# A change to a kernel

A Trainium2 kernel in raw Bass. Each change is traced through the code before it is run; then its result is given, and at the end why.

## The inputs

From the reference program:

~~~python
kernel_name = 'mk_flamingo_gated_d1_seqx_r8_662c69'
~~~

The reference program's inputs, by name, type and shape:

~~~text
x: float32 [16, 128, 256]
ctx_2048: float32 [16, 128, 256]
g_xattn: float32 [1]
g_ffn: float32 [1]
L0_xattn_Wq: float32 [256, 256]
L0_xattn_bq: float32 [256]
L0_xattn_Wkv: float32 [256, 512]
L0_xattn_bkv: float32 [512]
L0_xattn_Wp: float32 [256, 256]
L0_xattn_bp: float32 [256]
L0_ffn_router_w: float32 [32, 256]
L0_ffn_expert_bias: float32 [32]
L0_ffn_gate_w: float32 [32, 128, 256]
L0_ffn_up_w: float32 [32, 128, 256]
L0_ffn_down_w: float32 [32, 256, 128]
L0_ffn_shared_gate_w: float32 [128, 256]
L0_ffn_shared_up_w: float32 [128, 256]
L0_ffn_shared_down_w: float32 [256, 128]
~~~

## The kernel

This version passes the check below. Parts that the changes do not touch are left out, as marked.

~~~python
from contextlib import ExitStack
import numpy as np
import concourse.bass as bass
from concourse import mybir
ALU = mybir.AluOpType
ACT = mybir.ActivationFunctionType
AX = mybir.AxisListType
F32 = mybir.dt.float32
BF16 = mybir.dt.bfloat16
F16 = mybir.dt.float16
U8 = mybir.dt.uint8
U16 = mybir.dt.uint16
I32 = mybir.dt.int32
U32 = mybir.dt.uint32
P = 128
ROUND = 1.5 * 2.0 ** 23
OFFSET = 1024.0
BIG = float(2 ** 17)
SENT = -3.0e38
LN255 = float(np.log(np.float64(255.0)))
class Queue:
    def __init__(self, eng):
        self.eng, self.passed = eng, {}
    def wait_ge(self, sem, value):
        if value > self.passed.get(id(sem), 0):
            self.passed[id(sem)] = value
            self.eng.wait_ge(sem, value)
class Steps:
    def __init__(self, queue, sem):
        self.queue, self.sem, self.n = queue, sem, 0
    def __call__(self, ins):
        ins.then_inc(self.sem, 1)
        self.n += 1
        self.queue.wait_ge(self.sem, self.n)
class Slots:
    def __init__(self):
        self.n = 0
    def upto(self, n):
        while self.n < n:
            self.n += 1
            yield
def build(nc, io):
    T, D = io["x"].shape
    H, HD = 16, D // 16
    E, K = io["router_wT"].shape[1], 4
    I = io["experts"].shape[1] // (E + 1) // (3 * D // P)
    NT, C = T // P, D // P
    PAIRS = H // 2
    REGION = T + P
    NTILE = (T * K - E) // P + E
    FE = 2 * C * I + D
    U = NT * H
    LAST = NT - 1
    with ExitStack() as ctx:
        scopes = [ctx]
        def sb(name, shape, dt=F32):
            return scopes[-1].enter_context(nc.sbuf_tensor(name, shape, dt))
        def sem(name):
            return ctx.enter_context(nc.semaphore(name))
# ... lines 60 to 68 left out
        before = sb("before", [P, P], BF16)
# ... lines 70 to 85 left out
        ident_b = sb("ident_b", [P, P], BF16)
        gates = sb("gates", [P, 2])
        banks = ctx.enter_context(nc.psum_tensor("banks", [P, 8, 512], F32))
        arena = sb("arena", [P, (NT * H * P + PAIRS * T + NT * D) // 2])
        Q_END, K_END = NT * H * P, NT * H * P + PAIRS * T
        arena_b = arena[:].bitcast(BF16)
        qT = arena_b[:, 0:Q_END].rearrange("p (t h q) -> p t h q", t=NT, h=H)
        kT = arena_b[:, Q_END:K_END].rearrange("p (c t) -> p c t", c=PAIRS)
        v_int = arena_b[:, K_END:K_END + NT * D].rearrange("p (n d) -> p n d", n=NT)
        W = arena[:, 0:(E + 1) * FE].rearrange("p (e f) -> p e f", e=E + 1)
        v_corr = sb("v_corr", [P, NT // 2, D], F16)
        minus_offset = sb("minus_offset", [P, P], F16)
        sq = sb("sq", [P, NT, H])
        neg_sq = sb("neg_sq", [P, NT, H])
        scopes.append(ExitStack())
        wq = sb("wq", [P, C, D])
        wkv = sb("wkv", [P, C, 2 * D])
# ... lines 103 to 105 left out
        vTi = qT[:, NT - 2:NT].rearrange("p t h q -> p t (h q)")
# ... lines 107 to 120 left out
        sk = sb("sk", [P, 2, 2, H])
        vmax = sb("vmax", [P, C])
        sv = sb("sv", [P, C])
        rv = sb("rv", [P, C])
        ones_b = sb("ones_b", [P, 2], BF16)
        scopes.pop().close()
        NB, NW, MR = 4, 3, 8
        words = sb("words", [P, NW, T], U16)
        pT = sb("pT", [P, NB, NT, P], F16)
        hmax = sb("hmax", [P, MR, 4])
        umax = sb("umax", [P, MR])
        nb_t = sb("nb_t", [P, MR])
        nbias = sb("nbias", [P, MR])
        psums = sb("psums", [P, NT, H, 2])
        norm = sb("norm", [P, NT, H])
        heads_out = xn
        bytes_of = words[:].bitcast(U8).rearrange("p b (t two) -> p b t two", two=2)
        word_f16 = words[:].bitcast(F16)
        hT_t = sb("hT_t", [P, C, P])
        stat = sb("stat", [P, 6])
        mean_var = sb("mean_var", [P, 2])
        small = sb("small", [P, 8])
        logit = sb("logit", [P, E])
        relu = sb("relu", [P, E])
# ... lines 145 to 149 left out
        mask_b = sb("mask_b", [P, E], BF16)
        R, NY, NX, NXT, NG = 4, 3, 4, 3, 8
        room = words[:].rearrange("p b t -> p (b t)").bitcast(F32)
        gu = room[:, 0:R * 2 * P].rearrange("p (r f) -> p r f", r=R)
        th = room[:, R * 2 * P:R * 3 * P].rearrange("p (r f) -> p r f", r=R)
        hid = room[:, R * 3 * P:R * 4 * P].rearrange("p (r f) -> p r f", r=R)
        y_sb = room[:, R * 4 * P:R * 4 * P + NY * D].rearrange("p (r f) -> p r f", r=NY)
        hidT = arena[:, (E + 1) * FE:(E + 1) * FE + R * P].rearrange("p (r f) -> p r f", r=R)
        room2 = pT[:].rearrange("p b n t -> p (b n t)").bitcast(F32)
        xg = room2[:, 0:NX * D].rearrange("p (r f) -> p r f", r=NX)
        xgT = room2[:, NX * D:(NX + NXT) * D].rearrange("p (r c t) -> p r c t", r=NXT, c=C)
        moved_f = room2[:, (NX + NXT) * D:(NX + NXT) * D + NT * K * E]
        moved = moved_f.rearrange("p (n k e) -> p n k e", n=NT, k=K)
# ... lines 163 to 189 left out
        def bank(k):
            return banks[:, k, :]
# ... lines 192 to 203 left out
        vsum_mm, vsum_read, vsum_done = sem("vsum_mm"), sem("vsum_read"), sem("vsum_done")
        wp_scaled, q_ready, words_filled, ones_b_made = sem("wp_scaled"), sem("q_ready"), sem("words_filled"), sem("ones_b_made")
        q_zero2 = sem("q_zero2")
        max_mm, max_out, max_unit, bias_half, bias_out = sem("max_mm"), sem("max_out"), sem("max_unit"), sem("bias_half"), sem("bias_out")
        exp_mm, exp_out, heads_mm = sem("exp_mm"), sem("exp_out"), sem("heads_mm")
        p_turned = [sem(f"p_turned{n}") for n in range(NB)]
        total_out, inverse_out, scale_out, heads_out_ok = sem("total_out"), sem("inverse_out"), sem("scale_out"), sem("heads_out_ok")
        fillers = sem("fillers")
        heads_turned, hT_out, attn_mm = sem("heads_turned"), sem("hT_out"), sem("attn_mm")
        mean_out, half_bits1, rstd_out, x2_normed = sem("mean_out"), sem("half_bits1"), sem("rstd_out"), sem("x2_normed")
        x2_turned, x2T_out, logit_mm, logit_out = sem("x2_turned"), sem("x2T_out"), sem("logit_mm"), sem("logit_out")
        relu_out, minus_abs, exp_small, plus_two, inverse2 = sem("relu_out"), sem("minus_abs"), sem("exp_small"), sem("plus_two"), sem("inverse2")
        soft_out, half_bits2, choose_out, top_out, top4_out = sem("soft_out"), sem("half_bits2"), sem("choose_out"), sem("top_out"), sem("top4_out")
# ... lines 217 to 229 left out
        yg_in = [sem(f"yg_in{n}") for n in range(NG)]
        row_added, out_st = sem("row_added"), sem("out_st")
        pe, dve, act, pool, sp = (Queue(e) for e in (nc.tensor, nc.vector, nc.scalar, nc.gpsimd, nc.sync))
        vstep, pstep = Steps(dve, dve_step), Steps(pool, pool_step)
        ITEMS = [("k", g) for g in range(NT // 2)] + [("q", g) for g in range(NT // 2)]
        NI = len(ITEMS)
        LAG_X, LAG_V = 3, 6
        EARLY = 6
        TILES = [("shared", t) for t in range(EARLY)] + [("expert", g) for g in range(NTILE)] + \
                [("shared", t) for t in range(EARLY, NT)]
        LAGS = 7
        ADD_BEHIND = 3
        def item_bank(n):
            return (n + 2) % 4
        def item_out_of_act(n, m):
            return 2 * n + m + 1 if n < NI // 2 else NI + 3 * (n - NI // 2) + 2 + m
        def tiles_until(j, kind):
            return sum(k == kind for k, _ in TILES[:max(j, 0)])
        def tensor_turn_x():
            for g in range(NT // 2):
                k = g % 2
                pe.wait_ge(ident_made, 3)
                pe.wait_ge(x_normed, 2 * g + 2)
                pe.wait_ge(xT_out, g - 1)
                for c in range(C):
                    for n in range(2):
                        ins = nc.tensor.transpose(bank(k)[:, (2 * c + n) * P:(2 * c + n + 1) * P],
                                                  xn[:, 2 * g + n, c * P:(c + 1) * P], ident[:])
                ins.then_inc(x_turned, 1)
        def tensor_project(n):
            what, g = ITEMS[n]
            k = item_bank(n)
            row, w, src = (1, wkv, cT) if what == "k" else (0, wq, xT)
            pe.wait_ge(w_in, 64)
            pe.wait_ge(ones_made, 1)
            if what == "k":
                pe.wait_ge(ctx_in, 16)
            else:
                pe.wait_ge(xT_out, g + 1)
            if k < 2 and n < 4:
                pe.wait_ge(xT_out, NT // 2 - 1 + k)
            pe.wait_ge(item_read, n - 3)
            for m in range(2):
                o = bank(k)[:, m * D:(m + 1) * D]
                for c in range(C):
                    nc.tensor.matmul(o, src[:, c, (2 * g + m) * P:(2 * g + m + 1) * P], w[:, c, 0:D], start=(c == 0), stop=False)
                ins = nc.tensor.matmul(o, ones[:], rows[:, row * D:(row + 1) * D], start=False, stop=True)
            ins.then_inc(item_mm, 1)
        def tensor_project_v():
            for c in range(C):
                for t in range(T // 512):
                    n = c * (T // 512) + t
                    k = 6 + t % 2
                    pe.wait_ge(gate_out, 2)
                    pe.wait_ge(v_out, n - 1)
                    for d in range(C):
                        ins = nc.tensor.matmul(bank(k), wkv[:, d, D + c * P:D + (c + 1) * P],
                                               cT[:, d, t * 512:(t + 1) * 512], start=(d == 0), stop=(d == C - 1))
                    ins.then_inc(v_mm, 1)
        def tensor_turn_v(g):
            pe.wait_ge(v_rounded, 1)
            pe.wait_ge(v_int_out, g - 1)
            tb = bank(6 + g % 2).bitcast(BF16)
            for n in range(4):
                for c in range(C):
                    ins = nc.tensor.transpose(tb[:, (2 * n + c) * P:(2 * n + c + 1) * P],
                                              vTi[:, c, (4 * g + n) * P:(4 * g + n + 1) * P], ident_b[:])
            ins.then_inc(v_turned, 1)
        def tensor_sum_v(g):
            k = 6 + g % 2
            pe.wait_ge(ones_b_made, 1)
            pe.wait_ge(v_int_out, NT // 4)
            pe.wait_ge(vsum_read, g - 1)
            for n in range(4):
                ins = nc.tensor.matmul(bank(k)[0:2, (n // 2) * D:(n // 2 + 1) * D], ones_b[:], v_int[:, 4 * g + n, :],
                                       start=(n % 2 == 0), stop=(n % 2 == 1))
            ins.then_inc(vsum_mm, 1)
        def tensor_turn_item(n):
            for m in range(2):
                pe.wait_ge(item_cut, n + 1)
                if n > 0:
                    pe.wait_ge(item_out_act, item_out_of_act(n - 1, m))
                if m == 1:
                    pe.wait_ge(item_out_dve, n - NI // 2)
                tb = bank(4 + m).bitcast(BF16)
                for pair in range(PAIRS):
                    ins = nc.tensor.transpose(tb[:, pair * P:(pair + 1) * P],
                                              q4[:, n % 2, m, 2 * pair:2 * pair + 2, :, :].rearrange("p h s d -> p (h s d)"),
                                              ident_b[:])
                ins.then_inc(item_turned, 1)
        def tensor_setup():
# ... lines 321 to 323 left out
            nc.tensor.matmul(bank(6)[:, 0:2], ones[:], rows[:, 3 * D:3 * D + 2], start=True, stop=True)
            nc.tensor.matmul(bank(6)[:, 2:2 + E], ones[:], eb[:], start=True, stop=True).then_inc(gate_mm, 1)
            for n in range(2):
                tensor_project(n)
            tensor_turn_x()
            tensor_project_v()
            for n in range(NI):
                if n + 2 < NI:
                    tensor_project(n + 2)
                if 2 <= n < 2 + NT // 4:
                    tensor_turn_v(n - 2)
                if 2 + NT // 4 <= n < 2 + NT // 2:
                    tensor_sum_v(n - 2 - NT // 4)
                if n > 0:
                    tensor_turn_item(n - 1)
            tensor_turn_item(NI - 1)
        def score(out, u, k0):
            t, h = divmod(u, H)
            return nc.tensor.matmul(out, qT[:, t, h, :], kT[:, h // 2, k0:k0 + 512], start=True, stop=True)
        def tensor_scores_max(u, m):
            j = 4 * u + m
            pe.wait_ge(max_out, j - 1)
            score(bank(j % 2), u, m * 512).then_inc(max_mm, 1)
        def tensor_scores_exp(u, half):
            j = 2 * u + half
            pe.wait_ge(exp_out, j - 1)
            for m in range(2):
                ins = score(bank(3 + 2 * (j % 2) + m), u, (2 * half + m) * 512)
            ins.then_inc(exp_mm, 1)
        def tensor_heads(u, half):
            t, h = divmod(u, H)
            cols = slice(h * HD, (h + 1) * HD)
            pe.wait_ge(p_turned[u % NB], 16 * (u // NB + 1))
            pe.wait_ge(heads_out_ok, t)
            for kt in range(half * NT // 2, (half + 1) * NT // 2):
                ins = nc.tensor.matmul(bank(7)[:, cols], pT[:, u % NB, kt, :], v_int[:, kt, cols],
                                       start=(kt == 0), stop=(kt == NT - 1))
                if kt % 2 == 0:
                    nc.tensor.matmul(bank(7)[:, cols], minus_offset[:], v_corr[:, kt // 2, cols], start=False, stop=False)
            if half == 1:
                ins.then_inc(heads_mm, 1)
        def tensor_after(t):
            s, ts = Slots(), slice(t * P, (t + 1) * P)
            yield from s.upto(2)
            pe.wait_ge(heads_out_ok, t + 1)
            pe.wait_ge(logit_out, t)
            for c in range(C):
                ins = nc.tensor.transpose(half_a[:, c * P:(c + 1) * P], heads_out[:, t, c * P:(c + 1) * P], ident[:])
            ins.then_inc(heads_turned, 1)
            yield from s.upto(6)
            pe.wait_ge(hT_out, t + 1)
            pe.wait_ge(wp_scaled, 1)
            nc.tensor.matmul(half_a, hT_t[:, 0, :], wp[:, 0, :], start=True, stop=False)
            yield from s.upto(7)
            nc.tensor.matmul(half_a, hT_t[:, 1, :], wp[:, 1, :], start=False, stop=False)
            yield from s.upto(8)
            nc.tensor.matmul(half_a, ones[:], rows[:, 2 * D:3 * D], start=False, stop=True).then_inc(attn_mm, 1)
            yield from s.upto(28)
            pe.wait_ge(x2_normed, t + 1)
            for c in range(C):
                ins = nc.tensor.transpose(half_a[:, c * P:(c + 1) * P], xn[:, t, c * P:(c + 1) * P], ident[:])
            ins.then_inc(x2_turned, 1)
            yield from s.upto(32)
            pe.wait_ge(x2T_out, t + 1)
            for c in range(C):
                ins = nc.tensor.matmul(half_a[:, 0:E], x2T[:, c, ts], wr[:, c, :], start=(c == 0), stop=(c == C - 1))
            ins.then_inc(logit_mm, 1)
            yield from s.upto(72)
            if t < LAST:
                pe.wait_ge(mask_out, t + 1)
            else:
                pe.wait_ge(mask_out, LAST)
                pe.wait_ge(mask_last, 1)
            pe.wait_ge(keys_raw, t)
            nc.tensor.matmul(half_b[:, 0:E], before[:], mask_b[:], start=True, stop=False)
            nc.tensor.matmul(half_b[:, 0:E], ones_sq[:], load[:], start=False, stop=True).then_inc(rank_mm, 1)
        def tensor_attention():
            pe.wait_ge(item_out_act, item_out_of_act(NI - 1, 1))
            pe.wait_ge(item_out_dve, NI // 2)
            pe.wait_ge(vsum_done, NT // 4)
            pe.wait_ge(iota_made, 8)
            after = []
            def slot():
                for a in after[::-1]:
                    next(a, None)
            for i in range(U + LAG_V):
                a, v = i - LAG_X, i - LAG_V
                for half in range(2):
                    if i < U:
                        tensor_scores_max(i, 2 * half)
                    if 0 <= a < U:
                        tensor_scores_exp(a, half)
                    slot()
                    if i < U:
                        tensor_scores_max(i, 2 * half + 1)
                    if v >= 0:
                        tensor_heads(v, half)
                    if half == 0:
                        slot()
                if v >= 0 and v % H == H - 1:
                    after = after[-1:] + [tensor_after(v // H)]
                slot()
            return slot
        def tensor_experts(slot):
            pe.wait_ge(max_out, 4 * U)
            pe.wait_ge(exp_out, 2 * U)
            for n in range(NB):
                pe.wait_ge(p_turned[n], 16 * (U // NB))
            pe.wait_ge(heads_out_ok, NT)
            expert_of = {}
            def turn_rows(j):
                kind, g = TILES[j]
                if kind != "expert":
                    return
                pe.wait_ge(xg_in[g % NX], 16 * (g // NX + 1))
                pe.wait_ge(t_copy, g - 1)
                for c in range(C):
                    ins = nc.tensor.transpose(bank(j % 2)[:, c * P:(c + 1) * P], xg[:, g % NX, c * P:(c + 1) * P], ident[:])
                ins.then_inc(t_turn, 1)
            def turn_hidden(j):
                pe.wait_ge(t_hid, j + 1)
                pe.wait_ge(t_hcopy, j - 1)
                nc.tensor.transpose(bank(4 + j % 2)[:, 0:P], hid[:, j % R, :], ident[:]).then_inc(t_hturn, 1)
            def gate_up(j):
                kind, t = TILES[j]
# ... lines 449 to 459 left out
            def name_expert(j):
                kind, g = TILES[j]
                if kind == "shared":
                    pe.wait_ge(expert_in[0], 16)
                    expert_of[j] = 0
                else:
                    pe.wait_ge(expert_in[0], 16 * ((E + 2) // 2))
                    pe.wait_ge(expert_in[1], 16 * ((E + 1) // 2))
                    pe.wait_ge(expert_out, 1)
                    expert_of[j] = nc.tensor.value_load(expert_i[0:1, g:g + 1], min_val=1, max_val=E)
            def down(j):
                kind, g = TILES[j]
                pe.wait_ge(t_hcopy, j + 1)
                pe.wait_ge(t_out, tiles_until(j - 1, "expert"))
                pe.wait_ge(t_shared, tiles_until(j - 1, "shared"))
                w = W[:, bass.ds(expert_of.pop(j), 1), 2 * C * I:FE].rearrange("p o f -> p (o f)")
                nc.tensor.matmul(bank(6 + j % 2)[:, 0:D], hidT[:, j % R, :], w, start=True, stop=True).then_inc(t_down, 1)
            def tiles(start, stop, beside):
                for i in range(start, stop + LAGS - 1):
                    for lag, part in ((0, turn_rows), (5, turn_hidden), (2, gate_up), (1, name_expert), (6, down)):
                        if start <= i - lag < stop:
                            part(i - lag)
                    beside()
            def slots():
                for _ in range(12):
                    slot()
# ... lines 486 to 514 left out
        def vector_quantise(n):
            what, g = ITEMS[n]
            b = n % 2
            x = quant[b]
            ps = bank(item_bank(n)).rearrange("p (n h d) -> p n h d", n=2, h=H)
            s = sk[:, b] if what == "k" else sq[:, 2 * g:2 * g + 2, :]
            scale = 1.0 if what == "k" else 0.25
            dve.wait_ge(item_mm, n + 1)
            dve.wait_ge(item_cut, n - 1)
            vstep(nc.vector.tensor_reduce(amax[:], ps, AX.X, ALU.max, apply_absolute_value=True))
            vstep(nc.vector.tensor_scalar(s, amax[:], scale / 127.0, 1e-8, ALU.mult, ALU.max))
            vstep(nc.vector.reciprocal(rec[:], s))
            if scale != 1.0:
                vstep(nc.vector.tensor_scalar(rec[:], rec[:], scale, None, ALU.mult))
            nc.vector.tensor_tensor(x, ps, rec[:].unsqueeze(3).broadcast_to([P, 2, H, HD]), ALU.mult).then_inc(item_read, 1)
            dve.wait_ge(item_read, n + 1)
            vstep(nc.vector.tensor_scalar(x, x, 127.0, -127.0, ALU.min, ALU.max))
            if what == "q":
                dve.wait_ge(item_turned, 2 * (n - 1))
                x = q4[:, b, :, :, 0, :]
            nc.vector.tensor_scalar(x, quant[b], ROUND, ROUND, ALU.add, ALU.subtract).then_inc(item_whole, 1)
        def vector_quantise_v():
            dve.wait_ge(v_out, C * T // 512)
            vstep(nc.vector.tensor_reduce(vmax[:], vT, AX.X, ALU.max, apply_absolute_value=True))
            vstep(nc.vector.tensor_scalar(sv[:], vmax[:], 1.0 / 127.0, 1e-8, ALU.mult, ALU.max))
            vstep(nc.vector.reciprocal(rv[:], sv[:]))
            for c in range(C):
                ins = nc.vector.tensor_scalar(vT[:, c, :], vT[:, c, :], rv[:, c:c + 1], 127.0, ALU.mult, ALU.min)
            vstep(ins)
            vstep(nc.vector.tensor_scalar(vT, vT, -127.0, ROUND, ALU.max, ALU.add))
            dve.wait_ge(zero_made, 1)
            nc.vector.tensor_scalar(vTi, vT, ROUND, None, ALU.subtract).then_inc(v_rounded, 1)
            dve.wait_ge(late_in, 48)
            for c in range(C):
                ins = nc.vector.tensor_scalar(wp[:, c, :], wp[:, c, :], sv[:, c:c + 1], None, ALU.mult)
            ins.then_inc(wp_scaled, 1)
        def vector_sum_v(g):
            sums = bank(6 + g % 2)[0:2, :]
            dve.wait_ge(ident_made, 3)
            dve.wait_ge(zero_made, 2)
            dve.wait_ge(slots_zero, 16)
            dve.wait_ge(vsum_mm, g + 1)
            vstep(nc.vector.tensor_copy(vs_hi, sums))
            nc.vector.tensor_tensor(vs_lo, sums, vs_hi, ALU.subtract).then_inc(vsum_read, 1)
            dve.wait_ge(vsum_read, g + 1)
            vstep(nc.vector.tensor_scalar(vs_lo, vs_lo, ident[0:2, 1:2], None, ALU.mult))
            nc.vector.scalar_tensor_tensor(out=v_corr[0:2, 2 * g:2 * g + 2, :].rearrange("p n d -> p (n d)"),
                                           in0=vs_hi, scalar=ident[0:2, 0:1], in1=vs_lo,
                                           op0=ALU.mult, op1=ALU.add).then_inc(vsum_done, 1)
            dve.wait_ge(vsum_done, g + 1)
        def vector_turn_item(n):
            what, g = ITEMS[n]
            if what == "q":
                dve.wait_ge(item_turned, 2 * n + 2)
                dve.wait_ge(q_zero2, 1)
                nc.vector.tensor_copy(qT[64:P, 2 * g + 1, 1:H:2, :],
                                      bank(5).bitcast(BF16).rearrange("p (c t) -> p c t", c=PAIRS)[64:P]).then_inc(item_out_dve, 1)
        def vector_setup():
            vstep(nc.vector.memset(q4[:], 0.0))
            nc.vector.memset(ones_b[:], 1.0).then_inc(ones_b_made, 1)
            vector_layer_norm()
            for n in range(NI):
                vector_quantise(n)
                if n == 1:
                    vector_quantise_v()
                if 2 + NT // 4 <= n < 2 + NT // 2:
                    vector_sum_v(n - 2 - NT // 4)
                if n > 0:
                    vector_turn_item(n - 1)
            vector_turn_item(NI - 1)
            dve.wait_ge(item_whole, NI)
            nc.vector.tensor_scalar(neg_sq[:], sq[:], -1.0, None, ALU.mult).then_inc(q_ready, 1)
        def vector_max(u, m):
            j = 4 * u + m
            dve.wait_ge(max_mm, j + 1)
            dve.wait_ge(bias_out, u // 2 - MR // 2 + 1)
            nc.vector.tensor_reduce(hmax[:, u % MR, m:m + 1], bank(j % 2), AX.X, ALU.max).then_inc(max_out, 1)
        def vector_max_units(u):
            two = slice(u % MR, u % MR + 2)
            dve.wait_ge(max_out, 4 * u + 8)
            nc.vector.tensor_reduce(umax[:, two], hmax[:, two, :], AX.X, ALU.max).then_inc(max_unit, 1)
        def vector_inverse(t):
            n = norm[:, t, :]
            dve.wait_ge(total_out, t + 1)
            nc.vector.reciprocal(n, n).then_inc(inverse_out, 1)
        def vector_norm(t):
            dve.wait_ge(scale_out, t + 1)
            dve.wait_ge(heads_mm, t * H + H)
            nc.vector.tensor_tensor(heads_out[:, t, :].rearrange("p (h d) -> p h d", h=H),
                                    bank(7)[:, 0:D].rearrange("p (h d) -> p h d", h=H),
                                    norm[:, t, :].unsqueeze(2).broadcast_to([P, H, HD]), ALU.mult).then_inc(heads_out_ok, 1)
        def newton(alu, step, x, y, t1):
            step(alu.tensor_tensor(t1, y, y, ALU.mult))
            step(alu.tensor_tensor(t1, t1, x, ALU.mult))
            yield
            step(alu.tensor_scalar(t1, t1, -0.5, 1.5, ALU.mult, ALU.add))
            step(alu.tensor_tensor(y, y, t1, ALU.mult))
            yield
        def first_root(alu, step, y):
            step(alu.tensor_scalar(y.bitcast(I32), y.bitcast(I32), -1.0, float(0x5f3759df), ALU.mult, ALU.add))
# ... lines 615 to 740 left out
            def slot():
                for a in after[::-1]:
                    next(a, None)
# ... lines 744 to 827 left out
            yield
            nc.vector.tensor_reduce(share[:], moved, AX.X, ALU.add).then_inc(share_out, 1)
            dve.wait_ge(share_out, 1)
        def vector_experts(slot):
            dve.wait_ge(exp_out, 2 * U)
            for n in range(NB):
                dve.wait_ge(p_turned[n], 16 * (U // NB))
            dve.wait_ge(heads_mm, U)
            vstep(nc.vector.tensor_scalar(half_gate[:], gates[:, 1:2], 0.5, None, ALU.mult))
            def hidden_copy(j):
                dve.wait_ge(t_hturn, j + 1)
                dve.wait_ge(t_down, j - R + 1)
                nc.vector.tensor_copy(hidT[:, j % R, :], bank(4 + j % 2)[:, 0:P]).then_inc(t_hcopy, 1)
            def clip(j):
                b = (0 if j < EARLY else 2) + j % 2
                dve.wait_ge(t_gu, j + 1)
                dve.wait_ge(t_tanh, j - R + 1)
                dve.wait_ge(t_hid, j - R + 1)
                nc.vector.tensor_scalar(gu[:, j % R, :], bank(b)[:, 0:2 * I], 7.0, -7.0, ALU.min, ALU.max).then_inc(t_clip, 1)
            def hidden(j):
                q = j % R
                dve.wait_ge(t_tanh, j + 1)
                dve.wait_ge(t_hturn, j - R + 1)
                nc.vector.scalar_tensor_tensor(out=hid[:, q, :], in0=th[:, q, :], scalar=1.0, in1=gu[:, q, 0:I],
                                               op0=ALU.add, op1=ALU.mult).then_inc(t_gate, 1)
                dve.wait_ge(t_gate, j + 1)
                nc.vector.tensor_tensor(hid[:, q, :], hid[:, q, :], gu[:, q, I:2 * I], ALU.mult).then_inc(t_hid, 1)
            def shared_add(j):
                kind, t = TILES[j]
                if kind == "shared":
                    dve.wait_ge(t_down, j + 1)
                    nc.vector.scalar_tensor_tensor(out=x_sb[:, t, :], in0=bank(6 + j % 2)[:, 0:D], scalar=half_gate[:],
                                                   in1=x_sb[:, t, :], op0=ALU.mult, op1=ALU.add).then_inc(t_shared, 1)
            def add_row(m):
                t, k = divmod(m, K)
                dve.wait_ge(yg_in[m % NG], 16 * (m // NG + 1))
                dve.wait_ge(row_added, m)
                dve.wait_ge(t_shared, t + 1)
                nc.vector.scalar_tensor_tensor(out=x_sb[:, t, :], in0=yg[:, m % NG, :], scalar=share[:, t, k:k + 1],
                                               in1=x_sb[:, t, :], op0=ALU.mult, op1=ALU.add).then_inc(row_added, 1)
            def tiles(start, stop, beside):
                for i in range(start, stop + LAGS - 1):
                    for lag, part in ((5, hidden_copy), (2, clip), (3, hidden), (6, shared_add)):
                        if start <= i - lag < stop:
                            part(i - lag)
                    beside(i)
            def slots(i):
                for _ in range(12):
                    slot()
            tiles(0, EARLY, slots)
            vector_find_tiles()
            places, added = vector_places(), [0]
            stored_from = EARLY + NTILE - 1 + LAGS - 1
            def beside(i):
                next(places, None)
                if i >= stored_from:
                    added[0] += 2
                    for m in range(max(added[0] - 2 - ADD_BEHIND, 0), max(added[0] - ADD_BEHIND, 0)):
                        add_row(m)
            tiles(EARLY, len(TILES), beside)
            for m in range(max(added[0] - ADD_BEHIND, 0), NT * K):
                add_row(m)
        def scalar_loads():
            nc.scalar.dma_start(cT[:], io["ctxT"].rearrange("(c p) t -> p c t", p=P)).then_inc(ctx_in, 16)
            nc.scalar.dma_start(wp[:], io["wp"].rearrange("(c p) d -> p c d", p=P)).then_inc(late_in, 16)
            nc.scalar.dma_start(wr[:], io["router_wT"].rearrange("(c p) e -> p c e", p=P)).then_inc(late_in, 16)
            nc.scalar.dma_start(eb[:], io["expert_bias"]).then_inc(late_in, 16)
        def scalar_fill(n):
            what, g = ITEMS[n]
            b = n % 2
            if what == "k":
                hi, mid = q4[:, b, :, :, 0, :], q4[:, b, :, :, 1, :]
                act.wait_ge(k_full, n + 1)
                act.wait_ge(item_turned, 2 * (n - 1))
                nc.scalar.copy(hi, kfull[b]).then_inc(k_hi, 1)
                act.wait_ge(k_rest, n + 1)
                nc.scalar.copy(mid, quant[b]).then_inc(k_mid, 1)
# ... lines 905 to 918 left out
        def scalar_setup():
# ... lines 920 to 929 left out
            for c in range(C):
                for t in range(T // 512):
                    act.wait_ge(v_mm, c * (T // 512) + t + 1)
                    act.wait_ge(x_turned, NT // 2)
                    nc.scalar.activation(vT[:, c, t * 512:(t + 1) * 512], bank(6 + t % 2), ACT.Identity,
                                         bias=bv[:, c:c + 1]).then_inc(v_out, 1)
            for n in range(NI):
                if 2 <= n < 2 + NT // 4:
                    g = n - 2
                    act.wait_ge(v_turned, g + 1)
                    nc.scalar.copy(v_int[:, 4 * g:4 * g + 4, :],
                                   bank(6 + g % 2).bitcast(BF16).rearrange("p (n d) -> p n d", n=4)).then_inc(v_int_out, 1)
# ... lines 942 to 945 left out
        def scalar_exp(u, half):
            t, h = divmod(u, H)
            j = 2 * u + half
            b0 = 3 + 2 * (j % 2)
            act.wait_ge(exp_mm, j + 1)
            act.wait_ge(bias_out, u // 2 + 1)
            if u >= NW:
                act.wait_ge(p_turned[(u - NW) % NB], 16 * ((u - NW) // NB + 1))
            nc.scalar.activation(bytes_of[:, u % NW, half * (T // 2):(half + 1) * (T // 2), 0:1],
                                 banks[:, b0:b0 + 2, :].rearrange("p m (n o) -> p (m n) o", o=1), ACT.Exp,
                                 bias=nbias[:, u % MR:u % MR + 1], scale=sq[:, t, h:h + 1],
                                 accum_out=psums[:, t, h, half:half + 1]).then_inc(exp_out, 1)
        def scalar_after(t):
            s, ts = Slots(), slice(t * P, (t + 1) * P)
            yield from s.upto(3)
            act.wait_ge(heads_turned, t + 1)
            nc.scalar.copy(hT_t[:].rearrange("p c t -> p (c t)"), half_a).then_inc(hT_out, 1)
            yield from s.upto(29)
            act.wait_ge(x2_turned, t + 1)
            nc.scalar.copy(x2T[:, :, ts], half_a.rearrange("p (c t) -> p c t", c=C)).then_inc(x2T_out, 1)
            yield from s.upto(36)
            act.wait_ge(minus_abs, t + 1)
            nc.scalar.activation(w2[:], w1[:], ACT.Exp).then_inc(exp_small, 1)
        def scalar_attention():
            after = []
            def slot():
                for a in after[::-1]:
                    next(a, None)
            act.wait_ge(words_filled, 1)
            for i in range(U + LAG_V):
                a, v = i - LAG_X, i - LAG_V
# ... lines 977 to 982 left out
                if v >= 0 and v % H == H - 1:
                    after = after[-1:] + [scalar_after(v // H)]
                slot()
            return slot
        def scalar_experts(slot):
            for n in range(NB):
                act.wait_ge(p_turned[n], 16 * (U // NB))
            act.wait_ge(heads_mm, U)
            def copy_rows(j):
                kind, g = TILES[j]
                if kind == "expert":
                    act.wait_ge(t_turn, g + 1)
                    act.wait_ge(t_gu, EARLY + g - NXT + 1)
                    nc.scalar.copy(xgT[:, g % NXT].rearrange("p c t -> p (c t)"), bank(j % 2)[:, 0:D]).then_inc(t_copy, 1)
            def gate(j):
                act.wait_ge(t_clip, j + 1)
                act.wait_ge(t_gate, j - R + 1)
                nc.scalar.activation(th[:, j % R, :], gu[:, j % R, 0:I], ACT.Tanh, scale=0.5).then_inc(t_tanh, 1)
            def out(j):
                kind, g = TILES[j]
                if kind == "expert":
                    act.wait_ge(t_down, j + 1)
                    act.wait_ge(y_st[g % NY], 16 * (g // NY))
                    nc.scalar.copy(y_sb[:, g % NY, :], bank(6 + j % 2)[:, 0:D]).then_inc(t_out, 1)
            def tiles(start, stop, slots):
                for i in range(start, stop + LAGS - 1):
                    for lag, part in ((0, copy_rows), (2, gate), (6, out)):
                        if start <= i - lag < stop:
                            part(i - lag)
                    for _ in range(slots):
                        slot()
            tiles(0, EARLY, 12)
            tiles(EARLY, len(TILES), 0)
# ... lines 1016 to 1040 left out
        def gpsimd_fill(n):
            what, g = ITEMS[n]
            b = n % 2
            x = quant[b]
            hi, mid, lo = (q4[:, b, :, :, j, :] for j in range(3))
            pool.wait_ge(item_whole, n + 1)
            if what == "q":
                nc.gpsimd.tensor_copy(mid, hi)
                nc.gpsimd.tensor_copy(lo, hi).then_inc(item_cut, 1)
                return
            nc.gpsimd.tensor_tensor(kfull[b], x, sk[:, b].unsqueeze(3).broadcast_to([P, 2, H, HD]), ALU.mult).then_inc(k_full, 1)
            pool.wait_ge(k_hi, n + 1)
            nc.gpsimd.tensor_tensor(x, kfull[b], hi, ALU.subtract).then_inc(k_rest, 1)
            pool.wait_ge(k_mid, n + 1)
            nc.gpsimd.tensor_tensor(lo, x, mid, ALU.subtract).then_inc(item_cut, 1)
        def gpsimd_setup():
            gpsimd_constants()
            for n in range(NI):
                if n == 1 + NT // 4:
                    pool.wait_ge(v_turned, NT // 4)
                    nc.gpsimd.memset(vTi, 0.0).then_inc(q_zero2, 1)
                gpsimd_fill(n)
            pool.wait_ge(item_turned, 2 * NI)
            pool.wait_ge(item_mm, NI)
            nc.gpsimd.memset(words[:], 0x6400).then_inc(words_filled, 1)
            nc.gpsimd.memset(choose[:], SENT).then_inc(fillers, 1)
            nc.gpsimd.memset(top4[:], SENT).then_inc(fillers, 1)
        def gpsimd_bias(u):
            t, h = divmod(u, H)
            two = slice(u % MR, u % MR + 2)
            pool.wait_ge(max_unit, u // 2 + 1)
            pool.wait_ge(exp_out, 2 * (u + 1 - MR) + 2)
            pool.wait_ge(q_ready, 1)
            nc.gpsimd.tensor_tensor(nb_t[:, two], umax[:, two], neg_sq[:, t, h:h + 2], ALU.mult).then_inc(bias_half, 1)
            pool.wait_ge(bias_half, u // 2 + 1)
            nc.gpsimd.tensor_scalar(nbias[:, two], nb_t[:, two], LN255, None, ALU.add).then_inc(bias_out, 1)
        def gpsimd_total(t):
            pool.wait_ge(exp_out, 2 * (t * H + H))
            nc.gpsimd.tensor_tensor(norm[:, t, :], psums[:, t, :, 0], psums[:, t, :, 1], ALU.add).then_inc(total_out, 1)
            pool.wait_ge(inverse_out, t + 1)
            nc.gpsimd.tensor_scalar(norm[:, t, :], norm[:, t, :], 1e-8, None, ALU.max).then_inc(scale_out, 1)
        def gpsimd_after(t):
            s = Slots()
# ... lines 1084 to 1151 left out
        def gpsimd_attention():
            after = []
            def slot():
                for a in after[::-1]:
                    next(a, None)
            for i in range(U + LAG_V):
                v = i - LAG_V
                slot()
                if v >= 0 and v % H == H - 1:
                    gpsimd_total(v // H)
                slot()
                slot()
                if i < U and i % 2 == 1:
                    gpsimd_bias(i - 1)
                if v >= 0 and v % H == H - 1:
                    after = after[-1:] + [gpsimd_after(v // H)]
                slot()
            return slot
        def gpsimd_experts(slot):
            for _ in range(12 * (EARLY + LAGS - 1)):
                slot()
            def fetch(g):
                pool.wait_ge(t_turn, g - NX + 1)
                pool.wait_ge(x_norm_st, 16 * NT)
                pool.wait_ge(rows_out, 1)
                nc.gpsimd.indirect_dma_start(
                    out=xg[:, g % NX, :], out_offset=None, in_=io["x_norm"],
                    in_offset=bass.IndirectOffsetOnAxis(ap=rows_i[:, g:g + 1].bitcast(U32), axis=0)).then_inc(xg_in[g % NX], 16)
# ... lines 1180 to 1195 left out
        def sync_setup():
            nc.sync.dma_start(x_sb[:], io["x"].rearrange("(n p) d -> p n d", p=P)).then_inc(x_in, 16)
            nc.sync.dma_start(wq[:], io["wq"].rearrange("(c p) d -> p c d", p=P)).then_inc(w_in, 16)
            nc.sync.dma_start(wkv[:], io["wkv"].rearrange("(c p) d -> p c d", p=P)).then_inc(w_in, 16)
            nc.sync.dma_start(rows[:], io["rows"]).then_inc(w_in, 16)
            nc.sync.dma_start(bv[:], io["bv"]).then_inc(w_in, 16)
            sp.wait_ge(zero_made, 2)
            nc.sync.dma_start(io["slots"].rearrange("(p n) o -> p (n o)", p=P), spare[:, 0:E * REGION // P]).then_inc(slots_zero, 16)
        def sync_weights(n):
            nc.sync.dma_start(W[:, n, :], io["experts"][:, n * FE:(n + 1) * FE]).then_inc(expert_in[n % 2], 16)
        def sync_attention():
            asked = 0
            stored = 0
            for i in range(U + LAG_V):
                a, v = i - LAG_X, i - LAG_V
                if 0 <= a < U:
                    sp.wait_ge(exp_out, 2 * a + 2)
                    if a >= NB:
                        sp.wait_ge(heads_mm, a - NB + 1)
                    nc.sync.dma_start_transpose(pT[:, a % NB, :, :], word_f16[:, a % NW, :]).then_inc(p_turned[a % NB], 16)
                    over = a // H
                    if over > 0 and a % 4 in (1, 3) and a % H > LAG_X and asked <= E and (asked + 1) * FE * 4 <= over * H * P * 2:
                        sp.wait_ge(exp_mm, 2 * over * H)
                        sp.wait_ge(max_mm, 4 * over * H)
                        sync_weights(asked)
                        asked += 1
# ... lines 1222 to 1225 left out
        def sync_x_norm(t):
            sp.wait_ge(x2_normed, t + 1)
            nc.sync.dma_start(io["x_norm"][t * P:(t + 1) * P, :], xn[:, t, :]).then_inc(x_norm_st, 16)
        def sync_experts(asked, stored):
            sp.wait_ge(max_mm, 4 * U)
            sp.wait_ge(exp_mm, 2 * U)
            sp.wait_ge(heads_mm, U)
            for n in range(asked, E + 1):
                sync_weights(n)
# ... lines 1235 to 1243 left out
        def tensor_program():
            tensor_setup()
            tensor_experts(tensor_attention())
        def vector_program():
            vector_setup()
            vector_experts(vector_attention())
        def scalar_program():
            scalar_setup()
            scalar_experts(scalar_attention())
        def gpsimd_program():
            gpsimd_setup()
            gpsimd_experts(gpsimd_attention())
        def sync_program():
            sync_setup()
            sync_experts(*sync_attention())
# ... lines 1259 to 1263 left out
def kernel(x, ctx_2048, g_xattn, g_ffn, L0_xattn_Wq, L0_xattn_bq, L0_xattn_Wkv, L0_xattn_bkv, L0_xattn_Wp,
# ... lines 1265 to 1269 left out
    D = x.shape[-1]
# ... lines 1271 to 1291 left out
    io = {k: nc.dram_tensor(f"in_{k}", a.shape, mybir.dt.from_np(a.dtype), kind="ExternalInput").ap()
          for k, a in arrays.items()}
    T = arrays["x"].shape[0]
    io["out"] = nc.dram_tensor("out_y", (T, D), F32, kind="ExternalOutput").ap()
    E, K = arrays["router_wT"].shape[1], 4
    io["slots"] = nc.dram_tensor("slots", (E * (T + 128), 1), F32, kind="Internal").ap()
    io["x_norm"] = nc.dram_tensor("x_norm", (T, D), F32, kind="Internal").ap()
    io["y_rows"] = nc.dram_tensor("y_rows", (((T * K - E) // 128 + E) * 128, D), F32, kind="Internal").ap()
# ... lines 1300 to 1303 left out
~~~

## The check

Each version is built for the chip and then run in the instruction-level simulator with its race detector on. The run must end, and the outputs must be finite and agree with the reference within bounds. A version can fail by a data race, a semaphore race, a deadlock, NaN or inf, wrong values, a read of memory that it has not written, or a refusal by the build. The simulator fills memory that was never written with NaN and refuses most reads of bytes that still belong to an earlier tile. The race detector takes semaphore waits and drains, with what follows from them, as order. Queue order serves between TensorE's matmuls and transposes, except in the row-tile case below; on another engine it does not order a compute instruction's write after an earlier compute instruction's read, whatever the distance. It also counts as data races, when nothing orders them, two engines on one PSUM bank and 32-partition quadrant, reads included; two matmuls from different row tiles of one tiling mode into one bank and quadrant; and two Pool instructions in which different Q7 cores both read or both write the same 16 partitions, the cores being counted from each operand's start partition. A wait on an engine's compute instruction covers its earlier compute instructions. Most reads of SBUF or PSUM bytes last written under another tensor's name are refused, padding included.

## Change 1, to the kernel above

~~~diff
--- before.py
+++ after.py
@@ -93,7 +93,7 @@
         kT = arena_b[:, Q_END:K_END].rearrange("p (c t) -> p c t", c=PAIRS)
         v_int = arena_b[:, K_END:K_END + NT * D].rearrange("p (n d) -> p n d", n=NT)
         W = arena[:, 0:(E + 1) * FE].rearrange("p (e f) -> p e f", e=E + 1)
-        v_corr = sb("v_corr", [P, NT // 2, D], F16)
+        v_corr = sb("v_corr", [P, NT // 4 + 1, D], F16)
         minus_offset = sb("minus_offset", [P, P], F16)
         sq = sb("sq", [P, NT, H])
         neg_sq = sb("neg_sq", [P, NT, H])
@@ -124,9 +124,12 @@
         rv = sb("rv", [P, C])
         ones_b = sb("ones_b", [P, 2], BF16)
         scopes.pop().close()
-        NB, NW, MR = 4, 3, 8
-        words = sb("words", [P, NW, T], U16)
-        pT = sb("pT", [P, NB, NT, P], F16)
+        NB, NW, NU, MR = 5, 3, 3, 8
+        WIDE, PACKED = NT // 2, NT // 4
+        CHUNKS = WIDE + PACKED
+        words = sb("words", [P, NW, CHUNKS * P], U16)
+        pT = sb("pT", [P, NB, CHUNKS, P], F16)
+        pU = sb("pU", [P, NU, PACKED, 2, P], BF16)
         hmax = sb("hmax", [P, MR, 4])
         umax = sb("umax", [P, MR])
         nb_t = sb("nb_t", [P, MR])
@@ -134,8 +137,10 @@
         psums = sb("psums", [P, NT, H, 2])
         norm = sb("norm", [P, NT, H])
         heads_out = xn
-        bytes_of = words[:].bitcast(U8).rearrange("p b (t two) -> p b t two", two=2)
-        word_f16 = words[:].bitcast(F16)
+        wide_bytes = words[:, :, 0:WIDE * P].bitcast(U8).rearrange("p b (t two) -> p b t two", two=2)
+        packed_bytes = words[:, :, WIDE * P:CHUNKS * P].bitcast(U8)
+        turned_bytes = pT[:, :, WIDE:CHUNKS, :].bitcast(U8).rearrange("p b c (q two) -> p b c two q", two=2)
+        turned = pT[:].bitcast(U16)
         hT_t = sb("hT_t", [P, C, P])
         stat = sb("stat", [P, 6])
         mean_var = sb("mean_var", [P, 2])
@@ -153,7 +158,8 @@
         gu = room[:, 0:R * 2 * P].rearrange("p (r f) -> p r f", r=R)
         th = room[:, R * 2 * P:R * 3 * P].rearrange("p (r f) -> p r f", r=R)
         hid = room[:, R * 3 * P:R * 4 * P].rearrange("p (r f) -> p r f", r=R)
-        y_sb = room[:, R * 4 * P:R * 4 * P + NY * D].rearrange("p (r f) -> p r f", r=NY)
+        room3 = pU[:].rearrange("p b c two t -> p (b c two t)").bitcast(F32)
+        y_sb = room3[:, 0:NY * D].rearrange("p (r f) -> p r f", r=NY)
         hidT = arena[:, (E + 1) * FE:(E + 1) * FE + R * P].rearrange("p (r f) -> p r f", r=R)
         room2 = pT[:].rearrange("p b n t -> p (b n t)").bitcast(F32)
         xg = room2[:, 0:NX * D].rearrange("p (r f) -> p r f", r=NX)
@@ -207,6 +213,7 @@
         max_mm, max_out, max_unit, bias_half, bias_out = sem("max_mm"), sem("max_out"), sem("max_unit"), sem("bias_half"), sem("bias_out")
         exp_mm, exp_out, heads_mm = sem("exp_mm"), sem("exp_out"), sem("heads_mm")
         p_turned = [sem(f"p_turned{n}") for n in range(NB)]
+        p_unpacked = sem("p_unpacked")
         total_out, inverse_out, scale_out, heads_out_ok = sem("total_out"), sem("inverse_out"), sem("scale_out"), sem("heads_out_ok")
         fillers = sem("fillers")
         heads_turned, hT_out, attn_mm = sem("heads_turned"), sem("hT_out"), sem("attn_mm")
@@ -233,12 +240,18 @@
         vstep, pstep = Steps(dve, dve_step), Steps(pool, pool_step)
         ITEMS = [("k", g) for g in range(NT // 2)] + [("q", g) for g in range(NT // 2)]
         NI = len(ITEMS)
-        LAG_X, LAG_V = 3, 6
+        LAG_X, LAG_U, LAG_V = 3, 6, 7
         EARLY = 6
         TILES = [("shared", t) for t in range(EARLY)] + [("expert", g) for g in range(NTILE)] + \
                 [("shared", t) for t in range(EARLY, NT)]
         LAGS = 7
         ADD_BEHIND = 3
+        def keys_of(kt):
+            if kt < NT // 2:
+                return slice(kt * P, (kt + 1) * P)
+            c, two = divmod(kt - NT // 2, 2)
+            start = T // 2 + 2 * c * P + two
+            return slice(start, start + 2 * P - 1, 2)
         def item_bank(n):
             return (n + 2) % 4
         def item_out_of_act(n, m):
@@ -293,7 +306,7 @@
             for n in range(4):
                 for c in range(C):
                     ins = nc.tensor.transpose(tb[:, (2 * n + c) * P:(2 * n + c + 1) * P],
-                                              vTi[:, c, (4 * g + n) * P:(4 * g + n + 1) * P], ident_b[:])
+                                              vTi[:, c, keys_of(4 * g + n)], ident_b[:])
             ins.then_inc(v_turned, 1)
         def tensor_sum_v(g):
             k = 6 + g % 2
@@ -332,7 +345,7 @@
                     tensor_project(n + 2)
                 if 2 <= n < 2 + NT // 4:
                     tensor_turn_v(n - 2)
-                if 2 + NT // 4 <= n < 2 + NT // 2:
+                if 2 + NT // 4 <= n < 2 + 3 * NT // 8:
                     tensor_sum_v(n - 2 - NT // 4)
                 if n > 0:
                     tensor_turn_item(n - 1)
@@ -350,18 +363,24 @@
             for m in range(2):
                 ins = score(bank(3 + 2 * (j % 2) + m), u, (2 * half + m) * 512)
             ins.then_inc(exp_mm, 1)
-        def tensor_heads(u, half):
+        def tensor_heads_wide(u):
             t, h = divmod(u, H)
             cols = slice(h * HD, (h + 1) * HD)
             pe.wait_ge(p_turned[u % NB], 16 * (u // NB + 1))
             pe.wait_ge(heads_out_ok, t)
-            for kt in range(half * NT // 2, (half + 1) * NT // 2):
-                ins = nc.tensor.matmul(bank(7)[:, cols], pT[:, u % NB, kt, :], v_int[:, kt, cols],
-                                       start=(kt == 0), stop=(kt == NT - 1))
+            for kt in range(WIDE):
+                nc.tensor.matmul(bank(7)[:, cols], pT[:, u % NB, kt, :], v_int[:, kt, cols], start=(kt == 0), stop=False)
                 if kt % 2 == 0:
                     nc.tensor.matmul(bank(7)[:, cols], minus_offset[:], v_corr[:, kt // 2, cols], start=False, stop=False)
-            if half == 1:
-                ins.then_inc(heads_mm, 1)
+        def tensor_heads_packed(u):
+            h = u % H
+            cols = slice(h * HD, (h + 1) * HD)
+            pe.wait_ge(p_unpacked, 2 * u + 2)
+            for c in range(PACKED):
+                for two in range(2):
+                    ins = nc.tensor.matmul(bank(7)[:, cols], pU[:, u % NU, c, two, :], v_int[:, WIDE + 2 * c + two, cols],
+                                           start=False, stop=(c == PACKED - 1 and two == 1))
+            ins.then_inc(heads_mm, 1)
         def tensor_after(t):
             s, ts = Slots(), slice(t * P, (t + 1) * P)
             yield from s.upto(2)
@@ -400,7 +419,7 @@
         def tensor_attention():
             pe.wait_ge(item_out_act, item_out_of_act(NI - 1, 1))
             pe.wait_ge(item_out_dve, NI // 2)
-            pe.wait_ge(vsum_done, NT // 4)
+            pe.wait_ge(vsum_done, NT // 8)
             pe.wait_ge(iota_made, 8)
             after = []
             def slot():
@@ -416,8 +435,10 @@
                     slot()
                     if i < U:
                         tensor_scores_max(i, 2 * half + 1)
-                    if v >= 0:
-                        tensor_heads(v, half)
+                    if v >= 0 and half == 0:
+                        tensor_heads_wide(v)
+                    if v >= 0 and half == 1:
+                        tensor_heads_packed(v)
                     if half == 0:
                         slot()
                 if v >= 0 and v % H == H - 1:
@@ -428,7 +449,7 @@
             pe.wait_ge(max_out, 4 * U)
             pe.wait_ge(exp_out, 2 * U)
             for n in range(NB):
-                pe.wait_ge(p_turned[n], 16 * (U // NB))
+                pe.wait_ge(p_turned[n], 16 * len(range(n, U, NB)))
             pe.wait_ge(heads_out_ok, NT)
             expert_of = {}
             def turn_rows(j):
@@ -577,7 +598,7 @@
                 vector_quantise(n)
                 if n == 1:
                     vector_quantise_v()
-                if 2 + NT // 4 <= n < 2 + NT // 2:
+                if 2 + NT // 4 <= n < 2 + 3 * NT // 8:
                     vector_sum_v(n - 2 - NT // 4)
                 if n > 0:
                     vector_turn_item(n - 1)
@@ -831,7 +852,7 @@
         def vector_experts(slot):
             dve.wait_ge(exp_out, 2 * U)
             for n in range(NB):
-                dve.wait_ge(p_turned[n], 16 * (U // NB))
+                dve.wait_ge(p_turned[n], 16 * len(range(n, U, NB)))
             dve.wait_ge(heads_mm, U)
             vstep(nc.vector.tensor_scalar(half_gate[:], gates[:, 1:2], 0.5, None, ALU.mult))
             def hidden_copy(j):
@@ -951,7 +972,8 @@
             act.wait_ge(bias_out, u // 2 + 1)
             if u >= NW:
                 act.wait_ge(p_turned[(u - NW) % NB], 16 * ((u - NW) // NB + 1))
-            nc.scalar.activation(bytes_of[:, u % NW, half * (T // 2):(half + 1) * (T // 2), 0:1],
+            out = wide_bytes[:, u % NW, :, 0:1] if half == 0 else packed_bytes[:, u % NW, :].unsqueeze(2)
+            nc.scalar.activation(out,
                                  banks[:, b0:b0 + 2, :].rearrange("p m (n o) -> p (m n) o", o=1), ACT.Exp,
                                  bias=nbias[:, u % MR:u % MR + 1], scale=sq[:, t, h:h + 1],
                                  accum_out=psums[:, t, h, half:half + 1]).then_inc(exp_out, 1)
@@ -986,7 +1008,7 @@
             return slot
         def scalar_experts(slot):
             for n in range(NB):
-                act.wait_ge(p_turned[n], 16 * (U // NB))
+                act.wait_ge(p_turned[n], 16 * len(range(n, U, NB)))
             act.wait_ge(heads_mm, U)
             def copy_rows(j):
                 kind, g = TILES[j]
@@ -1062,7 +1084,7 @@
                 gpsimd_fill(n)
             pool.wait_ge(item_turned, 2 * NI)
             pool.wait_ge(item_mm, NI)
-            nc.gpsimd.memset(words[:], 0x6400).then_inc(words_filled, 1)
+            nc.gpsimd.memset(words[:, :, 0:WIDE * P], 0x6400).then_inc(words_filled, 1)
             nc.gpsimd.memset(choose[:], SENT).then_inc(fillers, 1)
             nc.gpsimd.memset(top4[:], SENT).then_inc(fillers, 1)
         def gpsimd_bias(u):
@@ -1074,6 +1096,11 @@
             nc.gpsimd.tensor_tensor(nb_t[:, two], umax[:, two], neg_sq[:, t, h:h + 2], ALU.mult).then_inc(bias_half, 1)
             pool.wait_ge(bias_half, u // 2 + 1)
             nc.gpsimd.tensor_scalar(nbias[:, two], nb_t[:, two], LN255, None, ALU.add).then_inc(bias_out, 1)
+        def gpsimd_unpack(u, part):
+            mine = slice(part * PACKED // 2, (part + 1) * PACKED // 2)
+            pool.wait_ge(p_turned[u % NB], 16 * (u // NB + 1))
+            pool.wait_ge(heads_mm, u - NU + 1)
+            nc.gpsimd.tensor_copy(pU[:, u % NU, mine, :, :], turned_bytes[:, u % NB, mine, :, :]).then_inc(p_unpacked, 1)
         def gpsimd_total(t):
             pool.wait_ge(exp_out, 2 * (t * H + H))
             nc.gpsimd.tensor_tensor(norm[:, t, :], psums[:, t, :, 0], psums[:, t, :, 1], ALU.add).then_inc(total_out, 1)
@@ -1159,10 +1186,14 @@
                 slot()
                 if v >= 0 and v % H == H - 1:
                     gpsimd_total(v // H)
+                if 0 <= i - LAG_U < U:
+                    gpsimd_unpack(i - LAG_U, 0)
                 slot()
                 slot()
                 if i < U and i % 2 == 1:
                     gpsimd_bias(i - 1)
+                if 0 <= i - LAG_U < U:
+                    gpsimd_unpack(i - LAG_U, 1)
                 if v >= 0 and v % H == H - 1:
                     after = after[-1:] + [gpsimd_after(v // H)]
                 slot()
@@ -1212,7 +1243,7 @@
                     sp.wait_ge(exp_out, 2 * a + 2)
                     if a >= NB:
                         sp.wait_ge(heads_mm, a - NB + 1)
-                    nc.sync.dma_start_transpose(pT[:, a % NB, :, :], word_f16[:, a % NW, :]).then_inc(p_turned[a % NB], 16)
+                    nc.sync.dma_start_transpose(turned[:, a % NB, :, :], words[:, a % NW, :]).then_inc(p_turned[a % NB], 16)
                     over = a // H
                     if over > 0 and a % 4 in (1, 3) and a % H > LAG_X and asked <= E and (asked + 1) * FE * 4 <= over * H * P * 2:
                         sp.wait_ge(exp_mm, 2 * over * H)
~~~

### Trace

1. Hunks in diff order.
 - `v_corr` goes from 8 to 5 rows of D.
 - `NB` goes from 4 to 5, and `NU=3`, `WIDE`, `PACKED`, `CHUNKS` are new. `words` and `pT` shrink to 12 chunks, and `pU` is new.
 - Byte views are replaced by `wide_bytes`, `packed_bytes`, `turned_bytes` and `turned`.
 - `y_sb` moves from `words` to `pU`.
 - New semaphore `p_unpacked`; `LAG_U=6`, and `LAG_V` goes from 6 to 7.
 - `keys_of` reorders v columns in `tensor_turn_v`.
 - `tensor_sum_v` and `vector_sum_v` run for fewer n, and the `vsum_done` wait becomes `NT // 8`.
 - `tensor_heads` splits into wide and packed parts in bank 7.
 - Final `p_turned` waits become `16 * len(range(n, U, NB))` on PE, DVE and ACT.
 - `scalar_exp` picks its output by half. The Pool memset covers only the wide words. `gpsimd_unpack` is added twice per iteration. The transposing DMA uses U16 views.

2. Sizes. `scores_exp` covers 4 pieces of 512, so T=2048, NT=16 and U=256. D is 256: two projections fill a 512-column bank. WIDE=8, PACKED=4, CHUNKS=12. Per partition, `words` is 3*1536*2=9216 B (was 12288), `pT` 5*1536*2=15360 B (was 16384), `pU` 3*4*2*128*2=6144 B, and `v_corr` 2560 B (was 4096). Net growth outside the setup scope is 512 B. The full total cannot be formed from the printed lines.

3. Do the overlaid views still fit? `room` is 2304 floats, and `gu`, `th`, `hid` use 4*4*128=2048. `room3` is 1536 floats, and `y_sb` uses 768. `room2` is 3840 floats: `xg` 1024, `xgT` 768, and `moved` 64*E, which is 2048 at E=32. All fit. Lines 163 to 189 are left out and may hold other views.

4. Are the keys paired rightly? Half 1 scores keys 1024..2047 in order, and ACT writes 1024 bytes into `packed_bytes`, so word w holds keys 1024+2w (low byte) and 1025+2w. After the transpose, chunk c, partition q, byte `two` is key 1024+2(128c+q)+two. `keys_of(8+2c+two)` starts at 1024+256c+two with step 2. The first, kt=8, gives 1024,1026,...,1278. The last, kt=15, has start 1793 and stop 2048, giving 128 elements ending at 2047, in bounds. `v_int[:, WIDE + 2 * c + two, cols]` uses the same index. The pairing is exact.

5. Offset correction. Wide words read as fp16 are 1024+byte, from 0x6400 in the high byte. Corrections run for kt=0,2,4,6 with `v_corr` rows 0..3. `tensor_sum_v` runs at n=6,7, so g=0,1, summing v tiles 0..7 in pairs; `vector_sum_v` writes rows 0..1 and 2..3. `vsum_done` reaches 2 = NT//8. Packed bytes become 0..255 in bf16, exact, and need no offset. Zeroing of `v_corr` is in the left-out constants; rows 0..3 lie inside the smaller tensor. Another waiter on `vsum_done` 4 is not in any printed line.

6. Does a removed vsum block leave banks 6 or 7 unordered? ACT's copies from them are covered by `pe.wait_ge(v_int_out, NT // 4)` at g=0. DVE's reads at g=0,1 are covered by the `vsum_done` 2 wait before attention. Closed.

7. Operand legality.
 - The ACT output is `[P,1024,1]` in either half, matching the input `[P,1024,1]`, and lands in SBUF.
 - The Pool copy reads U8 `[P,2,2,128]` with byte step 2 and writes BF16 of the same shape in `pU`. No PSUM is involved.
 - The transposing DMA moves `[128,1536]` to `[128,12,128]`, 2-byte elements, issued from SP with an SBUF destination. The Trainium skill asks for a 2-byte dtype and names bf16 and fp16 as the examples; U16 has the size. Acceptance of U16 by the builder is not printed. Using U16 on both sides also avoids reading packed byte pairs as fp16 NaN.
 - The v transpose operand has element step 2 along the free dimension, within one partition.

8. Is every byte written before it is read? The memset fills `words[:, :, 0:1024]`, and ACT overwrites the low bytes in half 0. The packed 512 words per slot are filled fully by half 1. SP waits for `exp_out` 2a+2, both halves. `pT` is filled whole by the DMA, and `pU` by two parts of 2 chunks each. Closed.

9. `words` reuse. ACT at u=3 waits `p_turned[0]` 16; at u=100 it waits `p_turned[97%5=2]` for 16*(19+1)=320, unit 97 being the 20th on that semaphore. Closed.

10. `pT` reuse. SP at a=5 waits `heads_mm` 1. Pool also reads slot 0 for unit 0: is that ordered? `heads_mm` 1 follows PE's `pe.wait_ge(p_unpacked, 2 * u + 2)`, i.e. 2, which follows both Pool copies. At a=255 the wait is 251, covering unit 250. Ordered.

11. `pU` reuse. Pool at u=3 waits `heads_mm` 1, where PE's packed matmuls of unit 0 read slot 0. At u=255 it waits 253, covering unit 252. PE waits `p_unpacked` up to 512 = 2*256. Closed.

12. Can different increments meet a `p_turned` wait? The next DMA on the same semaphore, unit u+5, needs `heads_mm` u+1, which follows both PE's and Pool's waits for u. ACT's wait for unit u-3 precedes its exp of u, while DMA u+2 needs `exp_out` 2u+6. Only one transpose per semaphore is in flight. Final counts: n=0 has units 0,5,...,255, so 52; the others have 51. `len(range(n, U, NB))` gives these. SP's expert start is covered by `heads_mm` U.

13. Bank 7 accumulation. Wide starts at kt=0 and leaves the group open; packed adds 8 matmuls with `start=False`. Between them come scores in banks 0, 1, 3..6 and one `tensor_after` slot, whose writes go to `half_a` or `half_b`. The old halves had the same interval, and no other head starts in bank 7 between. `heads_mm` comes on the last packed matmul. DVE's norm waits for it, and the next tile waits `heads_out_ok`.

14. Is there a cycle? PE iteration i needs Pool's unpack of unit i-7, issued at Pool iteration i-1. That Pool iteration needs the transpose of unit i-7, whose scores PE issued at i-4, and `heads_mm` i-9, PE iteration i-3. Bias at odd Pool iteration i-1 needs maxima of units i-2 and i-1, whose scores precede PE iteration i. At a tile end, Pool's total waits for DVE's inverse, whose own wait is only for Pool's total. At i=22, PE packed(15) needs Pool iteration 21, before the total at 22. The last unpack is at i=261, the last heads at i=262, inside `range(U + LAG_V)`. DVE's exact order in `vector_attention` is left out; printed dependences show no cycle.

15. Overlays of setup memory. `pU` and the shifted small tensors lie over other setup buffers. Their first writers follow `max_mm`, `p_turned` or Pool's `item_turned` 2*NI and `item_mm` NI. The final turn follows the final `item_cut`, which follows the last `item_whole`, so DVE, Pool and PE setup reads are behind it. ACT's packed writes follow `words_filled`. Closed.

16. Expert phase. ACT writes `y_sb` in `pU` after `act.wait_ge(heads_mm, U)`, behind every PE read and Pool write. DVE's `moved` and ACT's `xgT` in `pT` follow the same count. Pool's `fetch` waits for `rows_out`, whose producer is left out.

17. Weighing: no fault follows from the printed lines. The riskiest new access is Pool's read of `turned_bytes` against SP's refill of the `pT` slot, closed by `sp.wait_ge(heads_mm, a - NB + 1)` through PE's `p_unpacked` wait. Remaining doubts are the builder's view of U16 transposes, 512 B more space, and left-out views and waits. The forecast is a pass.

Verdict before the run: it passes the check (chance of passing: 77 in 100).

### Result

The version passed the check. It also gave the right result on a Trainium2 chip.

## Why change 1 passed

A near version produced NaN or inf:

~~~text
NonfiniteError: words has 51 nan elements, 0.02593994140625%
~~~

From that version to this one:

~~~diff
--- before.py
+++ after.py
@@ -141,5 +141,5 @@
         packed_bytes = words[:, :, WIDE * P:CHUNKS * P].bitcast(U8)
         turned_bytes = pT[:, :, WIDE:CHUNKS, :].bitcast(U8).rearrange("p b c (q two) -> p b c two q", two=2)
-        word_f16 = words[:].bitcast(F16)
+        turned = pT[:].bitcast(U16)
         hT_t = sb("hT_t", [P, C, P])
         stat = sb("stat", [P, 6])
@@ -1244,5 +1244,5 @@
                     if a >= NB:
                         sp.wait_ge(heads_mm, a - NB + 1)
-                    nc.sync.dma_start_transpose(pT[:, a % NB, :, :], word_f16[:, a % NW, :]).then_inc(p_turned[a % NB], 16)
+                    nc.sync.dma_start_transpose(turned[:, a % NB, :, :], words[:, a % NW, :]).then_inc(p_turned[a % NB], 16)
                     over = a // H
                     if over > 0 and a % 4 in (1, 3) and a % H > LAG_X and asked <= E and (asked + 1) * FE * 4 <= over * H * P * 2:
~~~

The packed half was the likeliest break. Half 1 writes two probability bytes into each 16-bit word, with no fixed high byte such as the 0x64 that the memset gives the wide words. Read as fp16, a word whose high byte is 124..127 or 252..255 has an all-ones exponent, hence inf or NaN.

The near version read `word_f16[:, a % NW, :]` in the transposing DMA, and its message names `words`. 51 divided by 0.02593994140625% is 196608 = 128 × 1536, exactly one slot of `words`.

The passing version keeps raw integers on both sides: `turned = pT[:].bitcast(U16)` and `dma_start_transpose(turned[:, a % NB, :, :], words[:, a % NW, :])`. Pool then converts single bytes through `turned_bytes`. The deciding rule, that a float view holding NaN patterns is rejected even when a DMA only moves it, comes from the message. The DMA as the reader that raised it is likely, since only it differs.

The skill page lists "2-byte (bf16, fp16) only" for this transpose on the ucode path; the uint16 one was built and gave the right result on the chip. The near version on the chip: not run.

The trace in hindsight. Step 7 decided it: U16 on both sides "avoids reading packed byte pairs as fp16 NaN". Steps 4, 5 and 8 support the data path.

Step 7 is false in saying the skill "names bf16 and fp16 as the examples": the page says "2-byte (bf16, fp16) only", on the ucode-transpose path. Step 13 is false in "one `tensor_after` slot": two `slot()` calls stand between wide and packed, one ending half 0 and one in half 1. It is also false in "scores in banks 0, 1, 3..6": between wide and packed only half 1's scores are issued, with m = 2 and 3 in banks 0 and 1, and `tensor_scores_exp(a, 1)`, whose j is odd, in banks 5 and 6. Neither slip touches bank 7.

The result settles the doubts over a U16 transpose and 512 B more space. Steps 3, 5, 14, 15 and 16 leaned partly on left-out lines.

To carry over. When a transposing DMA starts to carry packed bytes instead of true fp16 values, check which 16-bit patterns the data can form and whether both operands are integer views.
